# Feed-forward layer-norm input: both halves gathered in one SBUF buffer, with one set of statistics and one normalise on the Vector engine

A Trainium2 kernel in raw Bass, reviewed for correctness before it was run.

## The reference

~~~python
import numpy as np
import jax
import jax.numpy as jnp
def _softmax(x, axis=-1):
    return jax.nn.softmax(x, axis=axis)
def _gelu(x):
    return jax.nn.gelu(x, approximate=True)
def _silu(x):
    return jax.nn.silu(x)
def _sigmoid(x):
    return jax.nn.sigmoid(x)
def _layernorm(x, axis=-1, eps=1e-05):
    m = jnp.mean(x, axis=axis, keepdims=True)
    v = jnp.var(x, axis=axis, keepdims=True)
    return (x - m) / jnp.sqrt(v + eps)
def _scatter_add(tgt, idx, src, axis=0):
    return tgt.at[idx].add(src)
def _segment_sum(src, seg, n):
    return jax.ops.segment_sum(src, seg, n)
kernel_name = 'mk_adaln_d1_jaxref_r8_37ece9'
def setup_inputs(seed: int=0):
    np.random.seed(seed)
    _w = jnp.asarray
    def _L0_attn_setup():
        import jax, jax.numpy as jnp
        import numpy as np
        INFTY_APPROX = 1e+30
        ROTARY_BASE = 10000.0
        D_HEAD = 128
        def rope(x, base=ROTARY_BASE):
            *_, length, width = x.shape
            half = width // 2
            positions = jnp.arange(length)[:, None].astype(jnp.float32)
            ang_freqs = jnp.power(base, -jnp.arange(half) / half)[None, :]
            radians = positions * ang_freqs
            cos = jnp.cos(radians).astype(x.dtype)[None, None]
            sin = jnp.sin(radians).astype(x.dtype)[None, None]
            even, odd = jnp.split(x, 2, axis=-1)
            return jnp.concatenate([even * cos - odd * sin, even * sin + odd * cos], axis=-1)
        key = jax.random.key(seed)
        ks = jax.random.split(key, 5)
        B, T, M, H, D = (2, 256, 128, 8, D_HEAD)
        x = jax.random.normal(ks[0], (B, T, M), dtype=jnp.float32)
        scale = M ** (-0.5)
        wq = jax.random.normal(ks[1], (M, H, D), dtype=jnp.float32) * scale
        wk = jax.random.normal(ks[2], (M, H, D), dtype=jnp.float32) * scale
        wv = jax.random.normal(ks[3], (M, H, D), dtype=jnp.float32) * scale
        wo = jax.random.normal(ks[4], (H, D, M), dtype=jnp.float32) * scale
        return {'x': x, 'wq': wq, 'wk': wk, 'wv': wv, 'wo': wo}
    _L0_attn_in = _L0_attn_setup()
    def _L0_ffn_setup():
        import jax, jax.numpy as jnp
        import numpy as np
        DIM = 128
        DEPTH = 6
        HEADS = 16
        DIM_HEAD = 64
        WINDOW = 32
        INNER = HEADS * DIM_HEAD
        DIM_INNER = int(DIM * 4 * 2 / 3)
        QK_SCALE = 8.0
        def shift_tokens(t):
            a, s = jnp.split(t, 2, -1)
            s = jnp.pad(s, ((0, 0), (1, 0), (0, 0)))[:, :-1]
            return jnp.concatenate([a, s], -1)
        def l2norm(t):
            return t / jnp.maximum(jnp.linalg.norm(t, axis=-1, keepdims=True), 1e-12)
        def rotate_half(x):
            x1, x2 = jnp.split(x, 2, -1)
            return jnp.concatenate([-x2, x1], -1)
        def rotary_tables(n):
            half = jnp.arange(0, DIM_HEAD, 2, dtype=jnp.float32)
            inv_freq = 1.0 / 10000.0 ** (half / DIM_HEAD)
            t = jnp.arange(n, dtype=jnp.float32)
            freqs = t[:, None] * inv_freq[None, :]
            freqs = jnp.concatenate([freqs, freqs], -1)
            base_scale = (half + 0.4 * DIM_HEAD) / (1.4 * DIM_HEAD)
            power = (t - n // 2) / (WINDOW // 2)
            scale = base_scale[None, :] ** power[:, None]
            scale = jnp.concatenate([scale, scale], -1)
            return (freqs, scale)
        def local_attention(q, k, v):
            b, h, n, d = q.shape
            w = WINDOW
            nw = n // w
            bq = q.reshape(b, h, nw, w, d)
            bk = k.reshape(b, h, nw, w, d)
            bv = v.reshape(b, h, nw, w, d)
            def look(t):
                p = jnp.pad(t, ((0, 0), (0, 0), (1, 0), (0, 0), (0, 0)))
                return jnp.concatenate([p[:, :, :nw], p[:, :, 1:]], axis=3)
            bk2, bv2 = (look(bk), look(bv))
            seq = jnp.arange(n).reshape(nw, w)
            seq_p = jnp.pad(seq, ((1, 0), (0, 0)), constant_values=-1)
            jt = jnp.concatenate([seq_p[:nw], seq_p[1:]], axis=1)
            it = seq[:, :, None]
            jb = jt[:, None, :]
            mask = (it < jb) | (it > jb + w) | (jb == -1)
            sim = jnp.einsum('bhwie,bhwje->bhwij', bq, bk2) * QK_SCALE
            sim = jnp.where(mask, -jnp.finfo(sim.dtype).max, sim)
            attn = jax.nn.softmax(sim, -1)
            out = jnp.einsum('bhwij,bhwje->bhwie', attn, bv2)
            return out.reshape(b, h, n, d)
        def attn_layer(x, Wqkv, qs, ksc, Wo):
            b, n, _ = x.shape
            qkv = x @ Wqkv
            q, k, v = jnp.split(qkv, 3, -1)
            sh = lambda t: t.reshape(b, n, HEADS, DIM_HEAD).transpose(0, 2, 1, 3)
            q, k, v = (sh(q), sh(k), sh(v))
            q = l2norm(q) * qs
            k = l2norm(k) * ksc
            freqs, scale = rotary_tables(n)
            cos, sin = (jnp.cos(freqs), jnp.sin(freqs))
            q = q * cos * scale + rotate_half(q) * sin * scale
            inv = 1.0 / scale
            k = k * cos * inv + rotate_half(k) * sin * inv
            out = local_attention(q, k, v)
            out = out.transpose(0, 2, 1, 3).reshape(b, n, INNER)
            return out @ Wo
        def ffn_layer(x, g, bln, W1, b1, W2, b2):
            mu = x.mean(-1, keepdims=True)
            var = ((x - mu) ** 2).mean(-1, keepdims=True)
            xn = (x - mu) / jnp.sqrt(var + 1e-05) * g + bln
            hg = xn @ W1 + b1
            a, gate = jnp.split(hg, 2, -1)
            return a * jax.nn.gelu(gate, approximate=False) @ W2 + b2
        key = jax.random.key(seed)
        ks = jax.random.split(key, 8)
        B, N = (2, 256)
        init = lambda k, shape: jax.random.normal(k, shape, jnp.float32) * 0.02
        return {'x': jax.random.normal(ks[0], (B, N, DIM), jnp.float32), 'Wqkv': init(ks[1], (DEPTH, DIM, 3 * INNER)), 'q_scale': jnp.ones((DEPTH, DIM_HEAD), jnp.float32), 'k_scale': jnp.ones((DEPTH, DIM_HEAD), jnp.float32), 'Wo': init(ks[2], (DEPTH, INNER, DIM)), 'ln_g': jnp.ones((DEPTH, DIM), jnp.float32), 'ln_b': jnp.zeros((DEPTH, DIM), jnp.float32), 'W1': init(ks[3], (DEPTH, DIM, 2 * DIM_INNER)), 'b1': jnp.zeros((DEPTH, 2 * DIM_INNER), jnp.float32), 'W2': init(ks[4], (DEPTH, DIM_INNER, DIM)), 'b2': jnp.zeros((DEPTH, DIM), jnp.float32)}
    _L0_ffn_in = _L0_ffn_setup()
    _L0_c = _w((lambda *s: np.random.randn(*s).astype(np.float32) * 0.05)(8, 128))
    _L0_wmod = _w((lambda *s: np.random.randn(*s).astype(np.float32) * 0.05)(128, 6 * 128) * 128 ** (-0.5))
    _d = {'L0_attn_x': _L0_attn_in['x'], 'L0_attn_wq': _L0_attn_in['wq'], 'L0_attn_wk': _L0_attn_in['wk'], 'L0_attn_wv': _L0_attn_in['wv'], 'L0_attn_wo': _L0_attn_in['wo'], 'L0_ffn_Wqkv': _L0_ffn_in['Wqkv'], 'L0_ffn_q_scale': _L0_ffn_in['q_scale'], 'L0_ffn_k_scale': _L0_ffn_in['k_scale'], 'L0_ffn_Wo': _L0_ffn_in['Wo'], 'L0_ffn_ln_g': _L0_ffn_in['ln_g'], 'L0_ffn_ln_b': _L0_ffn_in['ln_b'], 'L0_ffn_W1': _L0_ffn_in['W1'], 'L0_ffn_b1': _L0_ffn_in['b1'], 'L0_ffn_W2': _L0_ffn_in['W2'], 'L0_ffn_b2': _L0_ffn_in['b2'], 'L0_c': _L0_c, 'L0_wmod': _L0_wmod}
    _x0 = _d['L0_attn_x']
    _d['L0_attn_x'] = jax.random.normal(jax.random.fold_in(jax.random.key(seed), 1), (8, 256, 128), dtype=_x0.dtype)
    del _x0
    return _d
def reference(L0_attn_x, L0_attn_wq, L0_attn_wk, L0_attn_wv, L0_attn_wo, L0_ffn_Wqkv, L0_ffn_q_scale, L0_ffn_k_scale, L0_ffn_Wo, L0_ffn_ln_g, L0_ffn_ln_b, L0_ffn_W1, L0_ffn_b1, L0_ffn_W2, L0_ffn_b2, L0_c, L0_wmod):
    def _L0_attn_ref(x, wq, wk, wv, wo):
        import jax, jax.numpy as jnp
        import numpy as np
        INFTY_APPROX = 1e+30
        ROTARY_BASE = 10000.0
        D_HEAD = 128
        def rope(x, base=ROTARY_BASE):
            *_, length, width = x.shape
            half = width // 2
            positions = jnp.arange(length)[:, None].astype(jnp.float32)
            ang_freqs = jnp.power(base, -jnp.arange(half) / half)[None, :]
            radians = positions * ang_freqs
            cos = jnp.cos(radians).astype(x.dtype)[None, None]
            sin = jnp.sin(radians).astype(x.dtype)[None, None]
            even, odd = jnp.split(x, 2, axis=-1)
            return jnp.concatenate([even * cos - odd * sin, even * sin + odd * cos], axis=-1)
        B, T, M = x.shape
        q = jnp.einsum('bim,mhd->bhid', x, wq)
        k = jnp.einsum('bim,mhd->bhid', x, wk)
        v = jnp.einsum('bim,mhd->bhid', x, wv)
        q = rope(q)
        k = rope(k)
        s = jnp.einsum('bhid,bhjd->bhij', q, k) / jnp.asarray(D_HEAD, q.dtype)
        i = jnp.arange(T)[:, None]
        j = jnp.arange(T)[None, :]
        mask = (i < j)[None, None]
        s = s - jnp.asarray(INFTY_APPROX, s.dtype) * mask
        p = jax.nn.softmax(s, axis=-1)
        o = jnp.einsum('bhij,bhjd->bhid', p, v)
        return jnp.einsum('bhid,hdm->bim', o, wo)
    def _L0_ffn_ref(x, Wqkv, q_scale, k_scale, Wo, ln_g, ln_b, W1, b1, W2, b2):
        import jax, jax.numpy as jnp
        import numpy as np
        DIM = 128
        DEPTH = 6
        HEADS = 16
        DIM_HEAD = 64
        WINDOW = 32
        INNER = HEADS * DIM_HEAD
        DIM_INNER = int(DIM * 4 * 2 / 3)
        QK_SCALE = 8.0
        def shift_tokens(t):
            a, s = jnp.split(t, 2, -1)
            s = jnp.pad(s, ((0, 0), (1, 0), (0, 0)))[:, :-1]
            return jnp.concatenate([a, s], -1)
        def l2norm(t):
            return t / jnp.maximum(jnp.linalg.norm(t, axis=-1, keepdims=True), 1e-12)
        def rotate_half(x):
            x1, x2 = jnp.split(x, 2, -1)
            return jnp.concatenate([-x2, x1], -1)
        def rotary_tables(n):
            half = jnp.arange(0, DIM_HEAD, 2, dtype=jnp.float32)
            inv_freq = 1.0 / 10000.0 ** (half / DIM_HEAD)
            t = jnp.arange(n, dtype=jnp.float32)
            freqs = t[:, None] * inv_freq[None, :]
            freqs = jnp.concatenate([freqs, freqs], -1)
            base_scale = (half + 0.4 * DIM_HEAD) / (1.4 * DIM_HEAD)
            power = (t - n // 2) / (WINDOW // 2)
            scale = base_scale[None, :] ** power[:, None]
            scale = jnp.concatenate([scale, scale], -1)
            return (freqs, scale)
        def local_attention(q, k, v):
            b, h, n, d = q.shape
            w = WINDOW
            nw = n // w
            bq = q.reshape(b, h, nw, w, d)
            bk = k.reshape(b, h, nw, w, d)
            bv = v.reshape(b, h, nw, w, d)
            def look(t):
                p = jnp.pad(t, ((0, 0), (0, 0), (1, 0), (0, 0), (0, 0)))
                return jnp.concatenate([p[:, :, :nw], p[:, :, 1:]], axis=3)
            bk2, bv2 = (look(bk), look(bv))
            seq = jnp.arange(n).reshape(nw, w)
            seq_p = jnp.pad(seq, ((1, 0), (0, 0)), constant_values=-1)
            jt = jnp.concatenate([seq_p[:nw], seq_p[1:]], axis=1)
            it = seq[:, :, None]
            jb = jt[:, None, :]
            mask = (it < jb) | (it > jb + w) | (jb == -1)
            sim = jnp.einsum('bhwie,bhwje->bhwij', bq, bk2) * QK_SCALE
            sim = jnp.where(mask, -jnp.finfo(sim.dtype).max, sim)
            attn = jax.nn.softmax(sim, -1)
            out = jnp.einsum('bhwij,bhwje->bhwie', attn, bv2)
            return out.reshape(b, h, n, d)
        def attn_layer(x, Wqkv, qs, ksc, Wo):
            b, n, _ = x.shape
            qkv = x @ Wqkv
            q, k, v = jnp.split(qkv, 3, -1)
            sh = lambda t: t.reshape(b, n, HEADS, DIM_HEAD).transpose(0, 2, 1, 3)
            q, k, v = (sh(q), sh(k), sh(v))
            q = l2norm(q) * qs
            k = l2norm(k) * ksc
            freqs, scale = rotary_tables(n)
            cos, sin = (jnp.cos(freqs), jnp.sin(freqs))
            q = q * cos * scale + rotate_half(q) * sin * scale
            inv = 1.0 / scale
            k = k * cos * inv + rotate_half(k) * sin * inv
            out = local_attention(q, k, v)
            out = out.transpose(0, 2, 1, 3).reshape(b, n, INNER)
            return out @ Wo
        def ffn_layer(x, g, bln, W1, b1, W2, b2):
            mu = x.mean(-1, keepdims=True)
            var = ((x - mu) ** 2).mean(-1, keepdims=True)
            xn = (x - mu) / jnp.sqrt(var + 1e-05) * g + bln
            hg = xn @ W1 + b1
            a, gate = jnp.split(hg, 2, -1)
            return a * jax.nn.gelu(gate, approximate=False) @ W2 + b2
        for i in range(DEPTH):
            x = attn_layer(shift_tokens(x), Wqkv[i], q_scale[i], k_scale[i], Wo[i]) + x
            x = ffn_layer(shift_tokens(x), ln_g[i], ln_b[i], W1[i], b1[i], W2[i], b2[i]) + x
        return x
    x = L0_attn_x
    mod = (_silu(L0_c) @ L0_wmod).reshape(L0_c.shape[0], 6, 1, -1)
    sa, ca, ga, sb, cb, gb = (mod[:, 0], mod[:, 1], mod[:, 2], mod[:, 3], mod[:, 4], mod[:, 5])
    ga = (2 * (ga >= 0) - 1) * jnp.maximum(jnp.abs(ga), 0.25)
    gb = (2 * (gb >= 0) - 1) * jnp.maximum(jnp.abs(gb), 0.25)
    h = _layernorm(x, axis=-1) * (1 + ca) + sa
    x = x + ga * _L0_attn_ref(h, L0_attn_wq, L0_attn_wk, L0_attn_wv, L0_attn_wo)
    h = _layernorm(x, axis=-1) * (1 + cb) + sb
    x = x + gb * _L0_ffn_ref(h, L0_ffn_Wqkv, L0_ffn_q_scale, L0_ffn_k_scale, L0_ffn_Wo, L0_ffn_ln_g, L0_ffn_ln_b, L0_ffn_W1, L0_ffn_b1, L0_ffn_W2, L0_ffn_b2)
    return x
_drawn_inputs = setup_inputs
def setup_inputs(seed=0):
    import zlib
    import numpy as np
    out = dict(_drawn_inputs(seed))
    spreads = {'L0_ffn_q_scale': (1.0, 0.6),
     'L0_ffn_k_scale': (1.0, 0.6),
     'L0_ffn_ln_g': (1.0, 0.6),
     'L0_ffn_ln_b': (0.0, 0.8),
     'L0_ffn_b1': (0.0, 0.8),
     'L0_ffn_b2': (0.0, 0.662)}
    factors = {'L0_attn_wq': 6.164, 'L0_attn_wk': 6.152, 'L0_ffn_W1': 7.452, 'L0_ffn_W2': 7.314}
    for name, (base, spread) in spreads.items():
        noise = np.random.default_rng([zlib.crc32(name.encode()), seed]).standard_normal(out[name].shape)
        drawn = base * np.exp(spread * noise) if base else spread * noise
        out[name] = jnp.asarray(drawn.astype(out[name].dtype))
    for name, factor in factors.items():
        out[name] = (out[name] * factor).astype(out[name].dtype)
    return out
~~~

## The kernel before

This version passed the check below.

Parts that the change does not touch are left out, as marked.

~~~python
from contextlib import ExitStack
import numpy as np
import concourse.bass as bass
from concourse import mybir
F32 = mybir.dt.float32
BF16 = mybir.dt.bfloat16
ACT = mybir.ActivationFunctionType
ALU = mybir.AluOpType
AX = mybir.AxisListType
P = 128
B, T, M = 8, 256, 128
NT = T // P
CH = 512
INNER = 1024
GROUPS = INNER // CH
DEPTH, HB, DB, WIN = 6, 16, 64, 32
NW = T // WIN
HA, DA = 8, 128
F = int(M * 4 * 2 / 3)
FCH = [min(P, F - n) for n in range(0, F, P)]
half = M // 2
FT = CH // P
FP = B * NT // FT
NEG = -1.0e30
QK = GROUPS * NT * 2
NCH = GROUPS * NT * 3
UNITS = 4
PAIRS = HB // 2
EPS = 1e-5
NEWTON = 3
RSQRT = 3 + 3 * NEWTON
I32 = mybir.dt.int32
FNORM = 4 + 3 * NEWTON
NORM = 4 + 3 * NEWTON
# ... lines 35 to 39 left out
def done(eng, ev, it, k=0):
# ... lines 41 to 43 left out
    eng.wait_ge(ev.sem, v)
def settle(eng, ev):
    eng.sem_inc(ev.sem, 1)
def free(eng, ev, it, k, ring):
    done(eng, ev, it, k - ring)
def build(nc, x, wq, wk, wv, wo, Wqkv, q_scale, k_scale, Wo, ln_g, ln_b, W1, b1, W2, b2, c, wmod,
          eye_in, masks_in, ropeA_in, ropeB_in, out):
    with ExitStack() as ctx:
        def sb(name, shape, dt=F32):
            return ctx.enter_context(nc.sbuf_tensor(name, shape, dt))
        def ev(name, per, credit=0, step=1):
            e = Ev(ctx.enter_context(nc.semaphore(name)), per, credit, step)
# ... lines 56 to 79 left out
        x1 = sb("x1", [P, B * NT, M])
        xr = sb("xr", [P, B * NT, M])
        gb = sb("gb", [P, B, M])
        wm = sb("wm", [P, 6 * M])
# ... lines 84 to 87 left out
        gate = sb("gate", [P, 2, M])
        ga = sb("ga", [P, 2, M])
        stat = sb("stat", [P, NT, 6])
        mv = sb("mv", [P, NT, 2])
        rstd = sb("rstd", [P, NT])
        var = sb("var", [P, NT])
        nt = sb("nt", [P, 2, 32])
        ln = sb("ln", [P, NT, M])
        hm = sb("hm", [P, NT, M])
        xcur = sb("xcur", [P, NT, M])
        hT = sb("hT", [P, T])
        xsT = sb("xsT", [P, T])
        raw = sb("raw", [P, 2, CH])
        sq = sb("sq", [P, 2, CH])
        ra = sb("ra", [P, 4, CH])
        rb = sb("rb", [P, 2, CH])
        qn = sb("qn", [P, 4, CH])
        ss = sb("ss", [P, 4, 8])
        sx = sb("sx", [P, 32])
        rs = sb("rs", [P, 4, 8])
        v = [sb(f"v{g}", [P, NT, CH]) for g in range(GROUPS)]
        vs = [sb(f"vs{g}", [P, NT, CH]) for g in range(GROUPS)]
        qT = [sb(f"qT{g}", [P, 4, T]) for g in range(GROUPS)]
        qd = [sb(f"qd{g}", [P, 4, NW, 2 * WIN]) for g in range(GROUPS)]
        kT = [sb(f"kT{g}", [P, 4, WIN + T]) for g in range(GROUPS)]
        dif = sb("dif", [P, 2, CH])
        pr = sb("pr", [P, 2, CH])
        mx = sb("mx", [P, 2, 8])
        sm = sb("sm", [P, 2, 8])
        rl = sb("rl", [P, 2, 8])
        pt = sb("pt", [P, 2, 4, 2, 2, 2 * WIN])
        ptA = sb("ptA", [P, 2, 3 * P])
        oT = sb("oT", [P, PAIRS, T])
        fst = sb("fst", [P, FT, 2, 6])
        fmv = sb("fmv", [P, FT, 2])
        frs = sb("frs", [P, FT])
        fnt = sb("fnt", [P, 3, FT])
        fln = qn[:, 0, :].rearrange("p (t m) -> p t m", t=FT)
        xnT = qn[:, 1, :]
        gel = rb
        fxa = raw[:, 0, 0:FT * half].rearrange("p (t m) -> p t m", t=FT)
        gT = ra
        yo = sb("yo", [P, NT, M])
        def bank(name):
            return ctx.enter_context(nc.psum_tensor(name, [P, CH], F32))
        pQ = [bank("pQ0"), bank("pQ1")]
        pT = bank("pT")
        pS = [bank("pS0"), bank("pS1")]
        pP = bank("pP")
        pO = bank("pO")
        pM = bank("pM")
        pV = [pO, pM]
        e_const = ev("e_const", 1, step=16 * 11)
        e_set = ev("e_set", 1)
        e_hold = ev("e_hold", 1)
        e_bar = ev("e_bar", 1)
        a_cT = ev("a_cT", 1)
        a_e = ev("a_e", 1)
        a_si = ev("a_si", 3)
        a_cb = ev("a_cb", 1)
        a_mo = ev("a_mo", 1)
        a_mc = ev("a_mc", 1)
        a_g = ev("a_g", 5)
        a_st = ev("a_st", 4)
        a_h = ev("a_h", 3)
        a_hT = ev("a_hT", 1)
        a_hc = ev("a_hc", 1)
        a_pj = ev("a_pj", NCH, NCH)
        a_ev = ev("a_ev", NCH, 2)
        a_ab = ev("a_ab", QK, 2)
        a_qn = ev("a_qn", QK, 2)
        a_tr = ev("a_tr", QK, 4)
        a_tc = ev("a_tc", QK, 1)
        a_S = ev("a_S", HA, HA)
# ... lines 162 to 173 left out
        a_str = ev("a_str", RSQRT)
        a_s2r = ev("a_s2r", RSQRT)
        a_x = ev("a_x", 2)
        e_wq = ev("e_wq", 1, step=16 * 8)
        e_w1 = ev("e_w1", 1, step=16 * 13)
        b_rp = ev("b_rp", 1)
        b_xc = ev("b_xc", 1)
        b_xt = ev("b_xt", 1, 1)
        b_xs = ev("b_xs", 1)
        b_pj = ev("b_pj", NCH, NCH)
        b_ev = ev("b_ev", NCH, 2)
        b_ss = ev("b_ss", QK)
        b_rs = ev("b_rs", GROUPS * NORM)
        b_ab = ev("b_ab", QK, 2)
        b_ad = ev("b_ad", QK, 2)
        b_qn = ev("b_qn", QK, 4)
        b_tr = ev("b_tr", QK, 4)
        b_tc = ev("b_tc", QK, 1)
        b_vs = [ev(f"b_vs{g}", 1, step=16 * 2) for g in range(GROUPS)]
        b_S = ev("b_S", UNITS, UNITS)
        b_mx = ev("b_mx", UNITS)
        b_sub = ev("b_sub", UNITS, 2)
        b_ex = ev("b_ex", UNITS, 2)
        b_sm = ev("b_sm", UNITS)
        b_rl = ev("b_rl", UNITS)
        b_pn = ev("b_pn", UNITS)
        b_pt = ev("b_pt", UNITS, 2)
        b_pc = ev("b_pc", UNITS, 1)
        b_pv = ev("b_pv", PAIRS, PAIRS)
        b_oc = ev("b_oc", PAIRS, 2)
        b_wo = ev("b_wo", 1, 1)
        b_wx = ev("b_wx", 1, 2)
        f_sh = ev("f_sh", 1)
        f_cp = ev("f_cp", 1)
        f_st = ev("f_st", 2)
        f_rs = ev("f_rs", FNORM, 0)
        f_la = ev("f_la", 1, 1)
        f_ls = ev("f_ls", 1, 1)
        f_xb = ev("f_xb", 1)
        f_lt = ev("f_lt", 1, 1)
        f_xn = ev("f_xn", 1, 1)
        f_h = ev("f_h", 3, 3)
        f_ge = ev("f_ge", 3)
        f_G = ev("f_G", 3, 3)
        f_y = ev("f_y", 3, 3)
        f_x = ev("f_x", 1, 1)
        o_m = ev("o_m", 3)
        o_out = ev("o_out", 1, step=16)
        block = ctx.enter_context(nc.Block())
        def barrier(eng, n):
            eng.drain().then_inc(e_bar.sem, 1)
            eng.wait_ge(e_bar.sem, (n + 1) * 4)
            settle(eng, e_hold)
        def rsqrt(e, evt, it, n, y, x_, h, t):
            k = [n * RSQRT]
            def then(i):
                i.then_inc(evt.sem, 1)
                done(e, evt, it, k[0])
                k[0] += 1
            then(e.tensor_scalar(t.bitcast(I32), x_.bitcast(I32), 1, None, ALU.arith_shift_right))
            then(e.tensor_scalar(y.bitcast(I32), t.bitcast(I32), -1.0, float(0x5F3759DF), ALU.mult, ALU.add))
            then(e.tensor_scalar(h, x_, -0.5, None, ALU.mult))
            for _ in range(NEWTON):
                then(e.tensor_tensor(t, y, y, ALU.mult))
                then(e.tensor_tensor(t, t, h, ALU.mult))
                then(e.scalar_tensor_tensor(y, t, 1.5, y, ALU.add, ALU.mult))
        def chunk(c):
            return c // 6, (c % 6) // 3, c % 3
        def a_front(en, e, b):
            if en == "dve":
                done(e, a_si, 0, 2)
                if not (isinstance(b, int) and b == 0):
                    done(e, a_mo, b - 1)
                e.tensor_copy(cb[:, :], cT[:, 3, bass.ds(b, 1)].to_broadcast([P, P])).then_inc(a_cb.sem, 1)
                xin = x0[:, bass.ds(b * NT, NT), :]
                settle(e, e_hold)
                for t in range(NT):
                    i = e.bn_stats(stat[:, t, :], xin[:, t, :])
                i.then_inc(a_st.sem, 1)
                done(e, a_st, b, 0)
                settle(e, e_hold)
                for t in range(NT):
                    i = e.bn_aggr(mv[:, t, :], stat[:, t, :])
                i.then_inc(a_st.sem, 1)
                done(e, a_st, b, 1)
# ... lines 259 to 261 left out
                for t in range(NT):
                    i = e.tensor_scalar(ln[:, t, :], xin[:, t, :], mv[:, t, 0:1], rstd[:, t:t + 1],
                                        ALU.subtract, ALU.mult)
                i.then_inc(a_st.sem, 1)
                done(e, a_mc, b)
# ... lines 267 to 281 left out
                done(e, a_g, b, 4)
                e.tensor_copy(gb[:, bass.ds(b, 1), :], gate[:, 1:2, :]).then_inc(a_h.sem, 1)
            if en == "pe":
                done(e, a_cb, b)
                free(e, a_ev, b, 1, 2)
                for n in range(2):
                    i = e.matmul(pQ[n][:, 0:3 * M], cb[:, :], wm[:, n * 3 * M:(n + 1) * 3 * M],
                                 start=True, stop=True)
                i.then_inc(a_mo.sem, 1)
                done(e, a_h, b, 1)
                for t in range(NT):
                    i = e.transpose(pM[:, t * M:(t + 1) * M], hm[:, t, :], ident)
                i.then_inc(a_hT.sem, 1)
            if en == "act":
# ... lines 296 to 298 left out
                for n in range(2):
                    i = e.copy(mod[:, 3 * n:3 * n + 3, :], pQ[n][:, 0:3 * M])
                i.then_inc(a_mc.sem, 1)
                done(e, a_hT, b)
                free(e, a_pj, b, 11, NCH)
                e.copy(hT[:, :], pM[:, 0:T]).then_inc(a_hc.sem, 1)
        def a_chunk(en, e, b, c_):
            g, t, kind = chunk(c_)
            j = g * 4 + t * 2 + kind
            if en == "pe":
# ... lines 309 to 312 left out
                e.matmul(pQ[c_ % 2][:, :], hT[:, t * P:(t + 1) * P], wqkvA[:, kind, g * CH:(g + 1) * CH],
                         start=True, stop=True).then_inc(a_pj.sem, 1)
            if en == "act":
                done(e, a_pj, b, c_)
                if kind == 2:
                    free(e, a_pv, b, 4 * g + 3, HA)
                    e.copy(v[g][:, t, :], pQ[c_ % 2][:, :]).then_inc(a_ev.sem, 1)
                else:
                    free(e, a_ab, b, j, 2)
                    e.copy(raw[:, j % 2, :], pQ[c_ % 2][:, :]).then_inc(a_ev.sem, 1)
            if en == "dve" and kind < 2:
                done(e, a_ev, b, c_)
                r = raw[:, j % 2, :].rearrange("p (h s d) -> p h s d", s=2, d=DA // 2)
                shape = [P, 4, 2, DA // 2]
                cos, sin = (ropeA[:, t:t + 1, n, :].rearrange("p o (s d) -> p o s d", s=2).to_broadcast(shape)
# ... lines 328 to 336 left out
        def a_turn(en, e, b, j):
# ... lines 338 to 344 left out
            if en == "act":
                done(e, a_tr, b, j)
                free(e, a_S, b, 4 * g + 3, HA)
                dst = kT[g][:, :, WIN + t * P:WIN + (t + 1) * P] if isk else qT[g][:, :, t * P:(t + 1) * P]
                e.copy(dst, pT[:, :].rearrange("p (h q) -> p h q", h=4)).then_inc(a_tc.sem, 1)
        def a_scores(en, e, b, h):
            g, s = h // 4, h % 2
            rows = ((0, P), (P, 3 * P))
            if en == "pe":
                done(e, a_tc, b, 4 * g + 3)
                free(e, a_ex, b, h, 2)
                e.matmul(pS[s][:, 0:3 * P], ident16[:, :], maskA[:, :], start=True, stop=False,
                         skip_group_check=True)
                for t, (lo, hi) in enumerate(rows):
                    i = e.matmul(pS[s][:, lo:hi], qT[g][:, h % 4, t * P:(t + 1) * P],
                                 kT[g][:, h % 4, WIN:WIN + (t + 1) * P], start=False, stop=True,
                                 skip_group_check=True)
                i.then_inc(a_S.sem, 1)
            if en == "dve":
                done(e, a_S, b, h)
                for t, (lo, hi) in enumerate(rows):
# ... lines 366 to 376 left out
        def a_norm(en, e, b, h):
            s = h % 2
            if en == "dve":
                done(e, a_ex, b, h)
                e.reciprocal(rl[:, s, 0:2], sm[:, s, 0:2]).then_inc(a_rl.sem, 1)
# ... lines 382 to 385 left out
        def a_values(en, e, b, h):
# ... lines 387 to 400 left out
            if en == "act":
                done(e, a_pt, b, h)
                free(e, a_pv, b, h, 2)
                e.copy(ptA[:, s, :], pP[:, 0:3 * P]).then_inc(a_pc.sem, 1)
                done(e, a_pv, b, h)
                if h == 0:
                    free(e, a_wo, b, 0, 1)
                e.copy(oT[:, h, :], pO[:, 0:T]).then_inc(a_oc.sem, 1)
        def a_out(en, e, b):
            if en == "pe":
                done(e, a_oc, b, HA - 1)
                done(e, a_hc, b)
                for t in range(NT):
                    for h in range(HA):
                        i = e.matmul(pM[:, t * M:(t + 1) * M], oT[:, h, t * P:(t + 1) * P], woA[:, h, :],
                                     start=(h == 0), stop=(h == HA - 1))
                i.then_inc(a_wo.sem, 1)
            if en == "dve":
                done(e, a_wo, b)
                xi, xo = x0[:, bass.ds(b * NT, NT), :], x1[:, bass.ds(b * NT, NT), :]
                e.tensor_tensor(yo[:, :, :], pM[:, 0:T].rearrange("p (t m) -> p t m", t=NT),
                                gate[:, 0:1, :].to_broadcast([P, NT, M]), ALU.mult).then_inc(a_y.sem, 1)
                done(e, a_y, b, 0)
# ... lines 424 to 472 left out
        def xt_copy(e, it, b):
            free(e, b_xt, it, 0, 1)
            settle(e, e_hold)
            e.tensor_copy(xcur[:, :, :], xr[:, bass.ds(b * NT, NT), :]).then_inc(b_xc.sem, 1)
        def xt_turn(e, it):
            done(e, b_xc, it)
# ... lines 479 to 482 left out
        def xt_shift(e, it):
            done(e, b_xt, it)
            free(e, b_pj, it, NCH - 1, NCH)
            e.copy(xsT[0:64, :], pM[0:64, 0:T])
            e.copy(xsT[64:P, 1:T], pM[64:P, 0:T - 1]).then_inc(b_xs.sem, 1)
        def proj(e, it, c_):
            g, t, kind = chunk(c_)
# ... lines 490 to 492 left out
            e.matmul(pQ[c_ % 2][:, :], xsT[:, t * P:(t + 1) * P], wqkvB[:, kind, g * CH:(g + 1) * CH],
                     start=True, stop=True).then_inc(b_pj.sem, 1)
        def evacuate(e, it, c_):
            g, t, kind = chunk(c_)
            j = g * 4 + t * 2 + kind
            done(e, b_pj, it, c_)
            if kind == 2:
                free(e, b_pv, it, 4 * g + 3, PAIRS)
                e.copy(v[g][:, t, :], pQ[c_ % 2][:, :]).then_inc(b_ev.sem, 1)
            else:
                free(e, b_ab, it, j, 2)
# ... lines 504 to 567 left out
        def turn_copy(e, it, j):
# ... lines 569 to 575 left out
            else:
                for s in range(2):
                    i = e.copy(qd[g][64 * s:64 * s + 64, :, 4 * t:4 * t + 4, WIN * s:WIN * s + WIN],
                               pT[64 * s:64 * s + 64, :].rearrange("p (h w q) -> p h w q", h=4, w=4))
                i.then_inc(b_tc.sem, 1)
        def scores(e, it, u):
            g, s = u // 2, u % 2
            done(e, b_tc, it, 4 * g + 3)
            free(e, b_sub, it, u, 2)
            e.matmul(pS[s][:, :], ident16[:, :], maskB[:, :], start=True, stop=False, skip_group_check=True)
            for p2 in range(2):
                for w in range(NW):
                    lo = p2 * 256 + (w // 2) * 64
                    i = e.matmul(pS[s][64 * (w % 2):64 * (w % 2) + 64, lo:lo + 64],
                                 qd[g][:, 2 * (u % 2) + p2, w, :],
                                 kT[g][:, 2 * (u % 2) + p2, WIN * w:WIN * w + 2 * WIN],
                                 start=False, stop=True, skip_group_check=True)
            i.then_inc(b_S.sem, 1)
        def less_max(e, it, u):
# ... lines 595 to 600 left out
            e.tensor_tensor(dif[:, s, :].rearrange("p (n k) -> p n k", k=64), sc,
                            mx[:, s, :].unsqueeze(2).to_broadcast([P, 8, 64]), ALU.subtract)\
             .then_inc(b_sub.sem, 1)
        def exponent(e, it, u):
# ... lines 605 to 627 left out
        def copy_p(e, it, u):
# ... lines 629 to 632 left out
            for h in range(2):
                i = e.copy(dst[64 * h:64 * h + 64, :, h, :], src[64 * h:64 * h + 64, :, :])
            i.then_inc(b_pc.sem, 1)
        def values(e, it, k, first=False, nxt=True):
            u, g, p2, pair = k // 2, k // 4, k % 2, k % 4
            if p2 == 0:
# ... lines 639 to 648 left out
            for t in range(NT):
                for par in range(2):
                    i = e.matmul(o[:, t, :, par, :], (v if par else vs)[g][:, t, pair * P:(pair + 1) * P],
                                 pt[:, u % 2, 2 * p2 + t, par, :, :], start=(t == 0 and par == 0), stop=True,
                                 skip_group_check=True)
            i.then_inc(b_pv.sem, 1)
        def copy_o(e, it, k):
# ... lines 656 to 659 left out
            for h in range(2):
                i = e.copy(oT[64 * h:64 * h + 64, k, :].rearrange("p (w q) -> p w q", q=WIN),
                           o[64 * h:64 * h + 64, :, h, :])
            i.then_inc(b_oc.sem, 1)
# ... lines 664 to 670 left out
        def out_add(e, it, b):
            done(e, b_wo, it)
            xd = xr[:, bass.ds(b * NT, NT), :]
            e.tensor_tensor(xd, pO[:, 0:T].rearrange("p (t m) -> p t m", t=NT), xd, ALU.add)\
             .then_inc(b_wx.sem, 1)
        def move_values(e, it, g):
            done(e, b_ev, it, g * 6 + 5)
            settle(e, e_hold)
            free(e, b_pv, it, 4 * g + 3, PAIRS)
            settle(e, e_hold)
            e.dma_start(vs[g][WIN:P, :, :], v[g][0:P - WIN, :, :]).then_inc(b_vs[g].sem, 16)
            e.dma_start(vs[g][0:WIN, 1, :], v[g][P - WIN:P, 0, :]).then_inc(b_vs[g].sem, 16)
        def slot(en, e, it, b, g, F_, K_, L_, first=False, nxt=False):
            ib, gb_ = (it, g - 1) if g else (it - 1, GROUPS - 1)
            il, gl = it - 1, g
            c0, j0 = 6 * g, 4 * g
# ... lines 687 to 689 left out
            F = lambda f, *a: steps.append((F_, f, a))
            K = lambda f, *a: steps.append((K_, f, a))
            L = lambda f, *a: steps.append((L_, f, a))
# ... lines 693 to 715 left out
            if en == "act":
# ... lines 717 to 735 left out
                K(copy_o, ib, k0 + 1)
            if en == "dve":
                F(rotate, it, j0)
                F(rotate, it, j0 + 1)
# ... lines 740 to 756 left out
                for j in range(4):
                    F(normalise, it, j0 + j)
            if en == "pool":
                F(rotate_add, it, j0)
                F(rotate_add, it, j0 + 1)
                F(rotate_add, it, j0 + 2)
                K(soft_norm, ib, u0)
                F(rotate_add, it, j0 + 3)
                K(soft_norm, ib, u0 + 1)
                if nxt:
                    F(xt_copy, it + 1, b + 1)
            for on, f, a in steps:
                if on:
                    f(e, *a)
        def b_pass(en, e, l, b, first=False, last=False):
            it = l * B + b
            slot(en, e, it, b, 0, True, not first, not first)
            slot(en, e, it, b, 1, True, True, not first, first, not last)
        def b_attention(en, e, l):
            if en == "pool":
                xt_copy(e, l * B, 0)
            if en == "pe":
                xt_turn(e, l * B)
            if en == "act":
                xt_shift(e, l * B)
            b_pass(en, e, l, 0, first=True)
            with e.Fori(1, B - 1) as b:
                b_pass(en, e, l, b)
            b_pass(en, e, l, B - 1, last=True)
            slot(en, e, (l + 1) * B, B, 0, False, True, True)
            slot(en, e, (l + 1) * B, B, 1, False, False, True)
        tiles = lambda f: bass.ds(f * FT, FT)
        def l_shift(e, it, f):
            free(e, f_ls, it, 0, 1)
            e.matmul(pM[:, 0:FT * half], down, xr[:, tiles(f), half:M], start=True, stop=False,
                     skip_group_check=True)
            o = pM[:, 0:FT * half].rearrange("p (b t m) -> p b t m", t=NT, m=half)
            e.matmul(o[:, :, 1, :], wrap, xr[:, tiles(f), half:M].rearrange("p (b t) m -> p b t m", t=NT)[:, :, 0, :],
                     start=False, stop=True, skip_group_check=True).then_inc(f_sh.sem, 1)
        def l_copy(e, it, f):
            free(e, f_la, it, 0, 1)
            settle(e, e_hold)
            e.tensor_copy(fxa, xr[:, tiles(f), 0:half]).then_inc(f_cp.sem, 1)
        def l_stats(e, it, f):
            for t in range(FT):
                e.bn_stats(fst[:, t, 0, :], xr[:, bass.ds(f * FT + t, 1), 0:half].rearrange("p o m -> p (o m)"))
            done(e, f_sh, it)
            settle(e, e_hold)
            for t in range(FT):
                i = e.bn_stats(fst[:, t, 1, :], pM[:, t * half:(t + 1) * half])
            i.then_inc(f_st.sem, 1)
            done(e, f_st, it, 0)
            settle(e, e_hold)
            for t in range(FT):
                i = e.bn_aggr(fmv[:, t, :], fst[:, t, :, :])
            i.then_inc(f_st.sem, 1)
        def l_chain(e, it):
            t, h, x_ = (fnt[:, n, :] for n in range(3))
            y = frs[:, :]
            k = [0]
            def then(i):
                i.then_inc(f_rs.sem, 1)
                k[0] += 1
            def before():
                done(e, f_rs, it, k[0] - 1)
            done(e, f_st, it, 1)
            then(e.tensor_scalar(x_, fmv[:, :, 1], EPS, None, ALU.add))
            yield
            before()
            then(e.tensor_scalar(t.bitcast(I32), x_.bitcast(I32), 1, None, ALU.arith_shift_right))
            yield
            before()
            free(e, f_la, it, 0, 1)
            then(e.tensor_scalar(y.bitcast(I32), t.bitcast(I32), -1.0, float(0x5F3759DF), ALU.mult, ALU.add))
            then(e.tensor_scalar(h, x_, -0.5, None, ALU.mult))
            yield
            for _ in range(NEWTON):
                before()
                then(e.tensor_tensor(t, y, y, ALU.mult))
                yield
                before()
                then(e.tensor_tensor(t, t, h, ALU.mult))
                yield
                before()
                then(e.scalar_tensor_tensor(y, t, 1.5, y, ALU.add, ALU.mult))
                yield
        def l_norm(e, it, f, dve):
            done(e, f_rs, it, FNORM - 1)
            settle(e, e_hold)
            done(e, f_cp, it)
            settle(e, e_hold)
            free(e, f_lt, it, 0, 1)
            settle(e, e_hold)
            for t in range(FT):
                if dve:
                    i = e.tensor_scalar(fln[:, t, half:M], pM[:, t * half:(t + 1) * half],
                                        fmv[:, t, 0:1], frs[:, t:t + 1], ALU.subtract, ALU.mult)
                else:
                    i = e.tensor_scalar(fln[:, t, 0:half], fxa[:, t, :],
                                        fmv[:, t, 0:1], frs[:, t:t + 1], ALU.subtract, ALU.mult)
            i.then_inc((f_ls if dve else f_la).sem, 1)
        def l_bias(e, it, f):
            done(e, f_la, it)
            settle(e, e_hold)
            xd = xr[:, tiles(f), :]
            e.tensor_tensor(xd, xd, b2b[:, :, :].to_broadcast([P, FT, M]), ALU.add).then_inc(f_xb.sem, 1)
        def l_turn(e, it):
            done(e, f_la, it)
            done(e, f_ls, it)
            free(e, f_xn, it, 0, 1)
            for t in range(FT):
                i = e.transpose(pT[:, t * P:(t + 1) * P], fln[:, t, :], ident)
            i.then_inc(f_lt.sem, 1)
        def l_scale(e, it):
            done(e, f_lt, it)
            free(e, f_h, it, 2, 3)
            e.tensor_scalar(xnT, pT[:, :], lng[:, 0:1], lnb[:, 0:1], ALU.mult, ALU.add)\
             .then_inc(f_xn.sem, 1)
        def m_hidden(e, it, n):
            k = FCH[n]
            if n == 0:
                done(e, f_xn, it)
            done(e, f_G, it, (-1, -2, 0)[n])
            for h, bk in ((1, pS), (0, pQ)):
                i = e.matmul(bk[n % 2][0:k, :], w1[:, h * F + n * P:h * F + n * P + k], xnT,
                             start=True, stop=True)
            i.then_inc(f_h.sem, 1)
        def m_gelu(e, it, n):
            k = FCH[n]
            done(e, f_h, it, n)
            done(e, f_G, it, n - 2 if n else -1)
            e.activation(gel[0:k, n % 2, :], pS[n % 2][0:k, :], ACT.Gelu, bias=b1c[0:k, 1, n:n + 1])\
             .then_inc(f_ge.sem, 1)
        def m_gate(e, it, n):
            k = FCH[n]
            done(e, f_ge, it, n)
            free(e, f_y, it, n, 3)
            e.scalar_tensor_tensor(gT[0:k, n, :], pQ[n % 2][0:k, :], b1c[0:k, 0, n:n + 1], gel[0:k, n % 2, :],
                                   ALU.add, ALU.mult).then_inc(f_G.sem, 1)
        def m_out(e, it, n):
            k = FCH[n]
            done(e, f_G, it, n)
            if n == 0:
                free(e, f_x, it, 0, 1)
            for t in range(FT):
                i = e.matmul(pO[:, t * P:(t + 1) * P], gT[0:k, n, t * P:(t + 1) * P], w2[0:k, n, :],
                             start=(n == 0 and t == 0), stop=(n == 2), skip_group_check=True)
            i.then_inc(f_y.sem, 1)
        def m_add(e, it, f):
            done(e, f_xb, it)
            done(e, f_y, it, 2)
            xd = xr[:, tiles(f), :]
            e.tensor_tensor(xd, pO[:, :].rearrange("p (t m) -> p t m", t=FT), xd, ALU.add).then_inc(f_x.sem, 1)
        def f_slot(en, e, it, f, M_, L_):
            steps = []
            m = lambda fn, *a: steps.append((M_, fn, a))
            n_ = lambda fn, *a: steps.append((L_, fn, a))
            nx = it + 1
            if en == "pe":
                n_(l_shift, nx, f + 1)
                m(m_hidden, it, 0)
                m(m_hidden, it, 1)
                m(m_out, it, 0)
                m(m_hidden, it, 2)
                m(m_out, it, 1)
                n_(l_turn, nx)
                m(m_out, it, 2)
            if en == "act":
                for n in range(3):
                    m(m_gelu, it, n)
            if en == "dve":
                chain = l_chain(e, nx)
                link = lambda *a: next(chain, None)
                n_(l_stats, nx, f + 1)
                n_(link)
                m(m_gate, it, 0)
                for _ in range(5):
                    n_(link)
                m(m_gate, it, 1)
                for _ in range(7):
                    n_(link)
                n_(l_norm, nx, f + 1, True)
                m(m_gate, it, 2)
                n_(l_scale, nx)
                m(m_add, it, f)
            if en == "pool":
                n_(l_copy, nx, f + 1)
                n_(l_norm, nx, f + 1, False)
                n_(l_bias, nx, f + 1)
            for on, fn, a in steps:
                if on:
                    fn(e, *a)
        def b_feed_forward(en, e, l):
            f_slot(en, e, l * FP - 1, -1, False, True)
            with e.Fori(0, FP - 1) as f:
                f_slot(en, e, l * FP + f, f, True, True)
            f_slot(en, e, l * FP + (FP - 1), FP - 1, True, False)
        def run(en, e):
            done(e, e_set, 0)
            if en == "pe":
                e.transpose(pM[:, 0:B], cr[:, :], eye[0:B, 0, 0:B]).then_inc(a_cT.sem, 1)
            if en == "act":
                done(e, a_cT, 0)
                e.activation(cT[:, 1, :], pM[:, 0:B], ACT.Exp, scale=-1.0)
                e.copy(cT[:, 0, :], pM[:, 0:B]).then_inc(a_e.sem, 1)
            if en == "dve":
                done(e, a_e, 0)
                e.tensor_scalar(cT[:, 1, :], cT[:, 1, :], 1.0, None, ALU.add).then_inc(a_si.sem, 1)
                done(e, a_si, 0, 0)
                e.reciprocal(cT[:, 2, :], cT[:, 1, :]).then_inc(a_si.sem, 1)
                done(e, a_si, 0, 1)
                e.tensor_tensor(cT[:, 3, :], cT[:, 0, :], cT[:, 2, :], ALU.mult).then_inc(a_si.sem, 1)
            barrier(e, 0)
            with e.Fori(0, B) as b:
                a_pass(en, e, b)
            barrier(e, 1)
            with e.Fori(0, DEPTH) as l:
                done(e, e_wq, l)
                if en == "dve":
                    e.tensor_tensor(rope[:, :, :, :], ropeB[:, :, :, :],
                                    qks[:, :, :].unsqueeze(1).to_broadcast([P, NT, 4, DB]), ALU.mult)\
                     .then_inc(b_rp.sem, 1)
                    done(e, b_rp, l)
                    settle(e, e_hold)
                b_attention(en, e, l)
                barrier(e, l * 2 + 2)
                done(e, e_w1, l)
                settle(e, e_hold)
                b_feed_forward(en, e, l)
                barrier(e, l * 2 + 3)
            if en == "dve":
                for b0 in range(0, 2):
                    lo, hi = b0 * B // 2, (b0 + 1) * B // 2
                    y = xr[:, lo * NT:hi * NT, :].rearrange("p (b t) m -> p b t m", t=NT)
                    e.tensor_tensor(y, y, gb[:, lo:hi, :].unsqueeze(2).to_broadcast([P, B // 2, NT, M]),
                                    ALU.mult).then_inc(o_m.sem, 1)
                done(e, o_m, 0, 1)
                e.tensor_tensor(x1[:, :, :], x1[:, :, :], xr[:, :, :], ALU.add).then_inc(o_m.sem, 1)
        def load_layer_attention(e, l):
            row = lambda a, n: a[bass.ds(l, 1), n].to_broadcast([P, n.stop - n.start])
            lo, hi, full = slice(0, DB // 2), slice(DB // 2, DB), slice(0, DB)
            e.dma_start(wqkvB[:, :, :], Wqkv[bass.ds(l, 1), :, :].rearrange("o m (n c) -> (o m) n c", n=3))\
             .then_inc(e_wq.sem, 16)
            e.dma_start(woB[:, :, :], Wo[bass.ds(l, 1), :, :].rearrange("o (k p) m -> p (o k) m", p=P))\
             .then_inc(e_wq.sem, 16)
            for n, a in enumerate((q_scale, k_scale)):
# ... lines 1003 to 1005 left out
        def load_layer_feed_forward(e, l):
            e.dma_start(w1[:, :], W1[bass.ds(l, 1), :, :].rearrange("o m f -> (o m) f")).then_inc(e_w1.sem, 16)
            for n in range(3):
                k = min(P, F - n * P)
                e.dma_start(w2[0:k, n, :], W2[bass.ds(l, 1), n * P:n * P + k, :].rearrange("o f m -> (o f) m"))\
                 .then_inc(e_w1.sem, 16)
            for n, k in enumerate(FCH):
                for h in range(2):
                    lo = h * F + n * P
                    e.dma_start(b1c[0:k, h, n:n + 1], b1[bass.ds(l, 1), lo:lo + k].rearrange("o f -> f o"))\
                     .then_inc(e_w1.sem, 16)
            e.dma_start(b2b[:, 0, :], b2[bass.ds(l, 1), :].to_broadcast([P, M])).then_inc(e_w1.sem, 16)
            e.dma_start(lng[:, :], ln_g[bass.ds(l, 1), :].rearrange("o m -> m o")).then_inc(e_w1.sem, 16)
            e.dma_start(lnb[:, :], ln_b[bass.ds(l, 1), :].rearrange("o m -> m o")).then_inc(e_w1.sem, 16)
        @block.sync
        def _(e):
# ... lines 1022 to 1031 left out
            with e.Fori(0, DEPTH) as l:
                e.wait_ge(e_bar.sem, l * 8 + 4)
                settle(e, e_hold)
                load_layer_attention(e, l)
                e.wait_ge(e_bar.sem, l * 8 + 8)
                settle(e, e_hold)
                load_layer_feed_forward(e, l)
                with e.Fori(0, B) as b:
# ... lines 1040 to 1048 left out
        def _(e):
# ... lines 1050 to 1058 left out
            e.tensor_copy(maskB[:, :], mask_f[:, 1, :]).then_inc(e_set.sem, 1)
            run("dve", e)
        @block.scalar
        def _(e):
# ... lines 1063 to 1066 left out
def tables():
    f = np.float32
    pos = np.arange(T, dtype=f)
    freq = np.power(f(10000.0), (-np.arange(half) / f(half)).astype(f)).astype(f)
    rad = (pos[:, None] * freq[None, :]).astype(f)
    c, s = np.cos(rad).astype(f), np.sin(rad).astype(f)
# ... lines 1073 to 1095 left out
_INS = ["L0_attn_x", "L0_attn_wq", "L0_attn_wk", "L0_attn_wv", "L0_attn_wo", "L0_ffn_Wqkv", "L0_ffn_q_scale",
        "L0_ffn_k_scale", "L0_ffn_Wo", "L0_ffn_ln_g", "L0_ffn_ln_b", "L0_ffn_W1", "L0_ffn_b1", "L0_ffn_W2",
        "L0_ffn_b2", "L0_c", "L0_wmod"]
def kernel(**inputs):
    import concourse.bacc as bacc
    from concourse.bass_utils import run_bass_kernel_spmd
    nc = bacc.Bacc("TRN2", target_bir_lowering=False, num_devices=1)
    arrays = {name: np.ascontiguousarray(inputs[name]) for name in _INS}
    for name, table in zip(("eye", "masks", "rope_a", "rope_b"), tables()):
        arrays[name] = table
    args = []
    for name, a in arrays.items():
        args.append(nc.dram_tensor(f"in_{name}", a.shape, mybir.dt.from_np(a.dtype), kind="ExternalInput").ap())
    args.append(nc.dram_tensor("out_0", (B, T, M), F32, kind="ExternalOutput").ap())
# ... lines 1110 to 1113 left out
~~~

## The change

The feed-forward LayerNorm used to run on two separate halves: the unshifted half from `xr`/`fxa` and the token-shifted half straight from PSUM bank `pM`. GpSimd now copies the first half and ScalarE copies the shifted half into one `[P, FT, M]` buffer `fx`. The Vector engine then does one `bn_stats`/`bn_aggr` and one `tensor_scalar` per token tile. This frees `pM` earlier, takes the normalise off GpSimd, and lets the `b2` bias be added into `xr` as soon as the shift matmuls have read it.

~~~diff
--- before.py
+++ after.py
@@ -117,16 +117,16 @@
         rl = sb("rl", [P, 2, 8])
         pt = sb("pt", [P, 2, 4, 2, 2, 2 * WIN])
         ptA = sb("ptA", [P, 2, 3 * P])
         oT = sb("oT", [P, PAIRS, T])
-        fst = sb("fst", [P, FT, 2, 6])
+        fst = sb("fst", [P, FT, 6])
         fmv = sb("fmv", [P, FT, 2])
         frs = sb("frs", [P, FT])
         fnt = sb("fnt", [P, 3, FT])
         fln = qn[:, 0, :].rearrange("p (t m) -> p t m", t=FT)
         xnT = qn[:, 1, :]
         gel = rb
-        fxa = raw[:, 0, 0:FT * half].rearrange("p (t m) -> p t m", t=FT)
+        fx = raw[:, 0, :].rearrange("p (t m) -> p t m", t=FT)
         gT = ra
         yo = sb("yo", [P, NT, M])
         def bank(name):
             return ctx.enter_context(nc.psum_tensor(name, [P, CH], F32))
@@ -203,13 +203,13 @@
         b_oc = ev("b_oc", PAIRS, 2)
         b_wo = ev("b_wo", 1, 1)
         b_wx = ev("b_wx", 1, 2)
         f_sh = ev("f_sh", 1)
-        f_cp = ev("f_cp", 1)
+        f_xa = ev("f_xa", 1)
+        f_xs = ev("f_xs", 1, 1)
         f_st = ev("f_st", 2)
         f_rs = ev("f_rs", FNORM, 0)
-        f_la = ev("f_la", 1, 1)
-        f_ls = ev("f_ls", 1, 1)
+        f_ln = ev("f_ln", 1, 1)
         f_xb = ev("f_xb", 1)
         f_lt = ev("f_lt", 1, 1)
         f_xn = ev("f_xn", 1, 1)
         f_h = ev("f_h", 3, 3)
@@ -786,30 +786,34 @@
             slot(en, e, (l + 1) * B, B, 0, False, True, True)
             slot(en, e, (l + 1) * B, B, 1, False, False, True)
         tiles = lambda f: bass.ds(f * FT, FT)
         def l_shift(e, it, f):
-            free(e, f_ls, it, 0, 1)
+            free(e, f_xs, it, 0, 1)
             e.matmul(pM[:, 0:FT * half], down, xr[:, tiles(f), half:M], start=True, stop=False,
                      skip_group_check=True)
             o = pM[:, 0:FT * half].rearrange("p (b t m) -> p b t m", t=NT, m=half)
             e.matmul(o[:, :, 1, :], wrap, xr[:, tiles(f), half:M].rearrange("p (b t) m -> p b t m", t=NT)[:, :, 0, :],
                      start=False, stop=True, skip_group_check=True).then_inc(f_sh.sem, 1)
-        def l_copy(e, it, f):
-            free(e, f_la, it, 0, 1)
+        def l_first(e, it, f):
+            free(e, f_ln, it, 0, 1)
             settle(e, e_hold)
-            e.tensor_copy(fxa, xr[:, tiles(f), 0:half]).then_inc(f_cp.sem, 1)
+            e.tensor_copy(fx[:, :, 0:half], xr[:, tiles(f), 0:half]).then_inc(f_xa.sem, 1)
+        def l_second(e, it):
+            done(e, f_sh, it)
+            free(e, f_ln, it, 0, 1)
+            e.copy(fx[:, :, half:M], pM[:, 0:FT * half].rearrange("p (t m) -> p t m", m=half)).then_inc(f_xs.sem, 1)
         def l_stats(e, it, f):
-            for t in range(FT):
-                e.bn_stats(fst[:, t, 0, :], xr[:, bass.ds(f * FT + t, 1), 0:half].rearrange("p o m -> p (o m)"))
-            done(e, f_sh, it)
+            done(e, f_xa, it)
+            settle(e, e_hold)
+            done(e, f_xs, it)
             settle(e, e_hold)
             for t in range(FT):
-                i = e.bn_stats(fst[:, t, 1, :], pM[:, t * half:(t + 1) * half])
+                i = e.bn_stats(fst[:, t, :], fx[:, t, :])
             i.then_inc(f_st.sem, 1)
             done(e, f_st, it, 0)
             settle(e, e_hold)
             for t in range(FT):
-                i = e.bn_aggr(fmv[:, t, :], fst[:, t, :, :])
+                i = e.bn_aggr(fmv[:, t, :], fst[:, t, :])
             i.then_inc(f_st.sem, 1)
         def l_chain(e, it):
             t, h, x_ = (fnt[:, n, :] for n in range(3))
             y = frs[:, :]
@@ -825,9 +829,8 @@
             before()
             then(e.tensor_scalar(t.bitcast(I32), x_.bitcast(I32), 1, None, ALU.arith_shift_right))
             yield
             before()
-            free(e, f_la, it, 0, 1)
             then(e.tensor_scalar(y.bitcast(I32), t.bitcast(I32), -1.0, float(0x5F3759DF), ALU.mult, ALU.add))
             then(e.tensor_scalar(h, x_, -0.5, None, ALU.mult))
             yield
             for _ in range(NEWTON):
@@ -839,31 +842,22 @@
                 yield
                 before()
                 then(e.scalar_tensor_tensor(y, t, 1.5, y, ALU.add, ALU.mult))
                 yield
-        def l_norm(e, it, f, dve):
+        def l_norm(e, it):
             done(e, f_rs, it, FNORM - 1)
-            settle(e, e_hold)
-            done(e, f_cp, it)
-            settle(e, e_hold)
             free(e, f_lt, it, 0, 1)
-            settle(e, e_hold)
             for t in range(FT):
-                if dve:
-                    i = e.tensor_scalar(fln[:, t, half:M], pM[:, t * half:(t + 1) * half],
-                                        fmv[:, t, 0:1], frs[:, t:t + 1], ALU.subtract, ALU.mult)
-                else:
-                    i = e.tensor_scalar(fln[:, t, 0:half], fxa[:, t, :],
-                                        fmv[:, t, 0:1], frs[:, t:t + 1], ALU.subtract, ALU.mult)
-            i.then_inc((f_ls if dve else f_la).sem, 1)
+                i = e.tensor_scalar(fln[:, t, :], fx[:, t, :], fmv[:, t, 0:1], frs[:, t:t + 1],
+                                    ALU.subtract, ALU.mult)
+            i.then_inc(f_ln.sem, 1)
         def l_bias(e, it, f):
-            done(e, f_la, it)
+            done(e, f_sh, it)
             settle(e, e_hold)
             xd = xr[:, tiles(f), :]
             e.tensor_tensor(xd, xd, b2b[:, :, :].to_broadcast([P, FT, M]), ALU.add).then_inc(f_xb.sem, 1)
         def l_turn(e, it):
-            done(e, f_la, it)
-            done(e, f_ls, it)
+            done(e, f_ln, it)
             free(e, f_xn, it, 0, 1)
             for t in range(FT):
                 i = e.transpose(pT[:, t * P:(t + 1) * P], fln[:, t, :], ident)
             i.then_inc(f_lt.sem, 1)
@@ -921,8 +915,9 @@
                 m(m_out, it, 1)
                 n_(l_turn, nx)
                 m(m_out, it, 2)
             if en == "act":
+                n_(l_second, nx)
                 for n in range(3):
                     m(m_gelu, it, n)
             if en == "dve":
                 chain = l_chain(e, nx)
@@ -934,15 +929,14 @@
                     n_(link)
                 m(m_gate, it, 1)
                 for _ in range(7):
                     n_(link)
-                n_(l_norm, nx, f + 1, True)
+                n_(l_norm, nx)
                 m(m_gate, it, 2)
                 n_(l_scale, nx)
                 m(m_add, it, f)
             if en == "pool":
-                n_(l_copy, nx, f + 1)
-                n_(l_norm, nx, f + 1, False)
+                n_(l_first, nx, f + 1)
                 n_(l_bias, nx, f + 1)
             for on, fn, a in steps:
                 if on:
                     fn(e, *a)
~~~

## The check

The check is the build for the chip, then a run in the instruction-level simulator with its race detector on. The run must end, and the outputs must be finite and agree with the reference within bounds. The ways it can end:

A. it passes
B. a data race: two accesses to the same memory (SBUF, PSUM or DRAM) that nothing orders, a PSUM bank conflict among them
C. a semaphore race: a wait that different increments can meet, or an increment or clear that is not ordered with a wait and can change what the wait sees
D. deadlock or hang: instructions wait on each other for ever, whether the build finds the cycle, the simulator stops, or the run times out
E. NaN or inf turns up in an output or on the way
F. wrong values: finite, but they differ from the reference by more than the check allows
G. a read of memory that was never written or still holds another tile's data, or an access out of bounds
H. the build refuses the kernel: no space, an operand or instruction that the hardware rules do not allow, or a check of the builder such as low-precision accumulation
I. the chip stops the program with an error

## The review, before the run

The change is confined to the L stage of `f_slot`. Four tiles run per layer: one in the prologue and three in `Fori(0, FP - 1)`.

**Counts.** `f_sh`, `f_xa`, `f_xs` and `f_ln` each get exactly one increment per tile, from PE, GpSimd, ScalarE and DVE respectively. That is 4 per layer, which matches `per=1` and `nx = l*FP .. l*FP+3`. `f_xs` and `f_ln` are waited with ring 1 and carry credit 1, like `f_la` and `f_ls` before them. `f_xa` is only waited with `done` and carries credit 0, like `f_cp`. Each semaphore has one incrementing engine in the loop, and three semaphores replace three. `f_rs` still gets 4 + 9 = 13 increments. The 13 `link` calls still exhaust the generator, because the removed `free(e, f_la, ...)` contained no yield.

**`fx` (= `raw[:, 0, :]`, 4×128 = 512 columns).** GpSimd writes columns 0:64 of each tile and ScalarE writes 64:128, so the bytes are disjoint although interleaved. DVE waits on both `f_xa` and `f_xs` before `bn_stats`. Both writers wait `free(e, f_ln, it, 0, 1)`, and `f_ln` rises after the last `tensor_scalar` that reads `fx`. Attention's use of `raw` lies beyond the barriers. No other feed-forward alias touches it: `gel` is `rb`, `gT` is `ra`, `fln` and `xnT` are in `qn`.

**`pM`.** PE writes it after `free(e, f_xs, ...)`. ScalarE reads it after `done(e, f_sh, it)`. DVE no longer reads it, so no bank conflict remains.

**`frs`, `fmv`, `fst`.** Only DVE touches them now. Dropping the `f_la` wait in `l_chain` is sound because GpSimd no longer reads `frs`. DVE's own previous `l_norm` is ordered by `f_ln` → `l_turn` → `f_lt` → the wait in `l_scale`. `bn_aggr` waits for the statistics, the chain waits for `bn_aggr`, and `l_norm` waits for the last Newton step.

**`fln`.** It is written after `free(e, f_lt, ...)` and read by PE after `done(e, f_ln, it)`.

**Deadlock.** `l_second(nx)` heads ScalarE's slot. It needs `l_shift(nx)`, which heads PE's slot, and `f_ln(it)` from the previous slot. `l_stats(nx)` needs only those and `l_first(nx)`. `l_norm` comes before `m_gate(it, 2)` and needs nothing from PE's later steps. `l_turn(nx)` waits on `l_norm`, which is behind `m_gate(it, 1)`, and that needs from PE only work issued earlier. No cycle.

**Shapes and numerics.** `bn_stats` into `[P, 6]` and `bn_aggr` from it repeat the 128-wide form used in `a_front`. The copies are fp32 `[P, 4, 64]` on both sides. All 128 columns are written before they are read. Concatenating before the statistics gives the same mean and variance.

**Waits.** `l_norm` loses its `settle` calls. `l_scale` and `m_gate` already place two bare waits before a DVE instruction.

**Least trust: `l_bias`.** It formerly waited on `f_la`; now it has only `done(e, f_sh, it)` before rewriting `xr[:, tiles(f), :]` in place. PE's read of `half:M` is covered by `f_sh`, and DVE no longer reads `xr` for statistics.

The remaining reader is `l_first`, which reads `xr[..., 0:half]` one instruction earlier on GpSimd. No `f_xa` wait separates them, and `f_sh(it)` may already be met, so the copy can still be running when `l_bias` issues. This is a write after a read on one in-order engine, on the same partitions.

The Trainium skill's GPSIMD Engine Reference says each core starts its next instruction only after finishing its share of the last, and warns only about partitions belonging to a different core. The skill's VectorE page likewise reports measured trouble for read-after-write, not for this direction. The kernel already relies on in-order completion, since one increment on the last instruction of a loop covers the earlier ones. A detector that demands a semaphore for every same-engine conflict would object here. One that compares bounding ranges would object to the interleaved `fx` writes.

Chances: A 0.72, B 0.19, C 0.02, D 0.02, E 0.005, F 0.02, G 0.01, H 0.01, I 0.005.

Forecast: A

## The result

The version failed with a data race.

~~~text
RaceCondition: Single-core race (core 0)
WRITE(xr) without proper synchronization with prior op READ(xr) which is Pool instruction #181, but this WRITE is only synchronized with Pool instructions through #180.
Prior Instruction I-538 :  PL TensorCopy out=[dt.float32@raw_set:[[1024, 128], [128, 4], [1, 64]]] in=[dt.float32@xr_set:[[2048, 128], [128, 4], [1, 64]]]  update:S[f_xa]++1
Current Instruction I-541 :  PL TensorTensor out=[dt.float32@xr_set:[[2048, 128], [1, 512]]] in=[dt.float32@xr_set:[[2048, 128], [1, 512]], dt.float32@b2b_set:[[128, 128], [0, 4], [1, 128]]] op=AluOpType.add  update:S[f_xb]++1
~~~

## The repair

A later version passed the same check. Against the failing version:

~~~diff
--- before.py
+++ after.py
@@ -847,18 +847,20 @@
             done(e, f_rs, it, FNORM - 1)
             free(e, f_lt, it, 0, 1)
             for t in range(FT):
                 i = e.tensor_scalar(fln[:, t, :], fx[:, t, :], fmv[:, t, 0:1], frs[:, t:t + 1],
                                     ALU.subtract, ALU.mult)
             i.then_inc(f_ln.sem, 1)
         def l_bias(e, it, f):
             done(e, f_sh, it)
             settle(e, e_hold)
+            done(e, f_xa, it)
+            settle(e, e_hold)
             xd = xr[:, tiles(f), :]
             e.tensor_tensor(xd, xd, b2b[:, :, :].to_broadcast([P, FT, M]), ALU.add).then_inc(f_xb.sem, 1)
         def l_turn(e, it):
             done(e, f_ln, it)
             free(e, f_xn, it, 0, 1)
             for t in range(FT):
                 i = e.transpose(pT[:, t * P:(t + 1) * P], fln[:, t, :], ident)
             i.then_inc(f_lt.sem, 1)
         def l_scale(e, it):
~~~

## Why

The fault is a missing wait in `l_bias`. Two GpSimd instructions touch the same bytes of `xr`, and no semaphore orders the second after the first.

The first is the copy in `l_first`: `e.tensor_copy(fx[:, :, 0:half], xr[:, tiles(f), 0:half]).then_inc(f_xa.sem, 1)`. The second is the in-place add in `l_bias`: `e.tensor_tensor(xd, xd, b2b[:, :, :].to_broadcast([P, FT, M]), ALU.add)`. The slot issues them in that order: `n_(l_first, nx, f + 1)`, then `n_(l_bias, nx, f + 1)`.

The overlap is real. The copy reads `[[2048, 128], [128, 4], [1, 64]]`, columns 0 to 63 of each of four 128-column tiles. The add writes `[[2048, 128], [1, 512]]`, which is all 512 columns of the same four tiles.

Between the two, GpSimd waits only on `done(e, f_sh, it)`. `f_sh` is raised by PE's second shift matmul. Before that matmul PE waited on `free(e, f_xs, it, 0, 1)`, which is ScalarE's copy of the previous tile. Neither depends on `f_xa` of the current tile. That semaphore is waited on only by DVE, in `l_stats`, downstream of the shift, and GpSimd waits on nothing further down that chain before the add.

So when the add issues, its waits do not prove that the copy has finished. The tool says exactly this: the read is Pool instruction #181, while the write "is only synchronized with Pool instructions through #180". The copy carries `update:S[f_xa]++1` and the add `update:S[f_xb]++1`, which identifies both lines.

The earlier version had the order. On GpSimd, `l_norm` stood between the copy and the bias add. Among its opening waits was `done(e, f_cp, it)`, a wait by GpSimd on its own copy, and `l_bias` then waited on `f_la`, raised by that same `l_norm`. The change moved the normalise to DVE and replaced the `f_la` wait by `done(e, f_sh, it)`. That covers PE's read of columns 64 to 127 but not GpSimd's read of columns 0 to 63.

The repair adds `done(e, f_xa, it)` and a second `settle(e, e_hold)` to `l_bias`. The wait is the cure: the add cannot start until the copy has completed, so the order is supplied and not merely hidden from the detector. The existing `done(e, f_sh, it)` is still needed, because `f_xa` says nothing of the shift matmuls. The added `settle` follows the kernel's pattern after such waits. No run shows whether it could be omitted.

The repair changes nothing else, and that version passed. The rest of the rewrite, with `fx`, `l_second`, the merged statistics and the move to DVE, therefore stands.

The printed message does not name the tile or layer in which the detector stopped, nor what Pool instruction #180 is. It also does not show whether the failing version would have given right numbers with the detector off (not run).

## On a chip

Probably only the checker objects, but that is an inference and was not run. The Trainium skill's GPSIMD Engine Reference says a core starts the next Pool instruction after finishing its share of the last, and its measured hazard is reading partitions that another core wrote; here the copy and the add cover the same 128 partitions, so each core meets only its own 16. If the add did overtake the copy, part of the LayerNorm input would already contain `b2`, and nothing shown measures this write-after-read case.

## The review in hindsight

The review found the exact pair, named the missing wait ("No `f_xa` wait separates them") and called `l_bias` the place of least trust. It then chose A, with B at 0.19.

The step that went wrong is taking "This is a write after a read on one in-order engine, on the same partitions" as order enough for the check, backed by "The kernel already relies on in-order completion, since one increment on the last instruction of a loop covers the earlier ones". That practice relies on a later completion implying earlier ones. It does not show that an instruction starts only after its predecessor has ended, which is nearer to what the detector asked of the add. The review said that a detector might demand a semaphore here, but it had no evidence that this one credits program order on GpSimd, and it still favoured A.

The printed code pointed the other way. The deleted lines held GpSimd's wait on its own copy, `done(e, f_cp, it)`. DVE likewise waits on its own events in `l_stats` and in `before()`. The review's own check of `fst`, `fmv` and `frs` relied on such waits. This same-engine conflict, left without a wait, should have counted as an open suspicion, and the letter should have been B.

## What to carry to other kernels

When work moves from one engine to another, list every wait that leaves with it, and ask which later instruction on the old engine was relying on it. For an in-place write, find every earlier reader of those bytes, readers on the same engine included, and point at a wait or an explicit drain that proves each one finished. The race detector run here did not accept program order on GpSimd as order between a read and a later overlapping write. A conflict of that kind without a semaphore can therefore fail the check even where the hardware may tolerate it.
